# A change to a kernel

A Trainium2 kernel in raw Bass. Each change is traced through the code before it is run; then its result is given, and at the end why.

## The kernel

This version passes the check below. Parts that the changes do not touch are left out, as marked.

~~~python
import math
from contextlib import ExitStack
import numpy as np
import concourse.bass as bass
from concourse import mybir
F32 = mybir.dt.float32
F32R = mybir.dt.float32r
BF16 = mybir.dt.bfloat16
I32 = mybir.dt.int32
I16 = mybir.dt.int16
ALU = mybir.AluOpType
ACT = mybir.ActivationFunctionType
# ... lines 13 to 17 left out
KC = F // P
H = 8
DH = F // H
NT = -(-N // P)
# ... lines 22 to 52 left out
XS = 4
BLOCKS = 7
BLOCK_TILES = [NT // BLOCKS + (i < NT % BLOCKS) for i in range(BLOCKS)]
FIRST_TILE = [sum(BLOCK_TILES[:b]) for b in range(BLOCKS)]
STEPS = [(e, i) for i in range(BLOCKS) for e in range(2)] + [(e, i) for e in range(2, NX) for i in range(BLOCKS)]
RAMP = 2 * BLOCKS
SHARE = RAMP + 1
FIRST_STEP = {e: STEPS.index((e, 0)) for e in range(NX)}
LAST_STEP = {e: STEPS.index((e, BLOCKS - 1)) for e in range(NX)}
SPLIT = {FIRST_STEP[e] - 2 + m: (e, m) for e in range(2, NX) for m in range(3)}
HALVES = [[(t, min(2, FIRST_TILE[b] + BLOCK_TILES[b] - t)) for t in range(FIRST_TILE[b], FIRST_TILE[b] + BLOCK_TILES[b], 2)]
          for b in range(BLOCKS)]
NA = 16
PAIRS = [(t, min(2, NT - t)) for t in range(0, NT, 2)]
PIECES = HALVES[0] + list(zip(FIRST_TILE[1:], BLOCK_TILES[1:]))
# ... lines 68 to 71 left out
def columns(b):
    left = N - FIRST_TILE[b] * P
    return min(BLOCK_TILES[b] * P, left + left % 2)
def cut(start, size):
    return slice(start, start + size) if isinstance(start, int) else bass.ds(start, size)
def need(eng, sem, count):
    if count > 0:
        eng.wait_ge(sem, count)
# ... lines 80 to 86 left out
def program(nc, a, out):
    with ExitStack() as ctx:
# ... lines 89 to 133 left out
        FM = sb("feat_rows", [P, KC, NPAD])
        mixed = FM[:, :, :].rearrange("p c (t n) -> p t c n", n=P)
# ... lines 136 to 144 left out
        tt_all = sb("TT", [P, 2 * MC * P])
        wq_all = sb("wqkv", [P, KC * C2])
        TT = [b[:, 0:2 * MC * P].rearrange("p (c n) -> p c n", c=MC) for b in (tt_all, tt_odd)]
# ... lines 148 to 210 left out
        uflat = U[:, :, :, :].rearrange("p a m n -> p (a m n)")
        early = uflat.bitcast(I32)
        dst_rows = early[0:NG, 0:EG]
        dst_l = early[:, EG:EG + NG * EC].rearrange("p (g c) -> p g c", c=EC)
        mod_l = early[:, EG + NG * EC:EG + 2 * NG * EC].rearrange("p (g c) -> p g c", c=EC)
        row_i = early[:, 2432:2432 + P]
        first_i = early[:, 2560:2560 + NG]
        firstm_i = early[:, 2560 + NG:2560 + 2 * NG]
        prod = uflat[:, 0:KC * C2].rearrange("p (k n) -> p k n", k=KC)
        xst = [uflat[:, i * XS * F:(i + 1) * XS * F].rearrange("p (t f) -> p t f", f=F) for i in range(2)]
        d16 = ohT[1][:, :].bitcast(I16)[0:NG, 0:EG]
        ohf = [oh[i][:, :, :].rearrange("p c w -> p (c w)") for i in range(2)]
        wx = ohf[0][:, 0:KC * HW].rearrange("p (k n) -> p k n", k=KC)
        hbias = ohf[0][:, KC * HW:(KC + 1) * HW]
        wT = ohf[1][:, 0:KC * F].rearrange("p (c n) -> p c n", c=KC)
        bcolb = ohf[1][:, KC * F:KC * F + 256].rearrange("p (c m) -> p c m", c=KC)
        row_f = ohf[1][:, 1024:1024 + P]
        wpw = oT[:, 0:MC * 32].rearrange("p (c o) -> p c o", c=MC)
        S = ohf[1][:, 0:2 * XP].rearrange("p (k n) -> p k n", k=KC)
        kbuf = [U[:, i, 0, :] for i in range(2)]
        vbuf = [U[:, i, 1, :] for i in range(2)]
        qbuf = [U[:, i, 2, :] for i in range(2)]
        nspill = exr[:, :, :].rearrange("p t h -> p (t h)").bitcast(BF16)
        spill = [junk[:, :].bitcast(BF16)[:, i * 512:(i + 1) * 512] for i in range(2)]
        wrh, wrl = wr2[:, :, 0:NX], wr2[:, :, NX:2 * NX]
        bo_raw, bo_hi = wres[:, 0, :], wres[:, 1, :]
        names = ("rstd f0 inv_f0 n2 n t0 t1 t2 fsq no2 rs nf2 ff scale nb").split()
        nd = {k: nodes[:, i, :] for i, k in enumerate(names)}
        s = {}
        for names_ in (
            "x_pad x_last w_in w_mix w_ffn edge_fill edges idn consts",
            "vchain achain gchain rsq_in rsq_out",
            "wa_ready wa_mm wx_ready rng_ready rng_out rng_in d16_ready d16_out",
            "rows_in xs_ready sym_tr tr_done fs_ready proj_mm hp_ready tout",
            "cm_in cm_tr cm_red cm_mm exs_in exs_out k_mm shifted cov_mm s_copied",
            "sw_mm prod_ready var_mm baff_ready acc_init",
            "z_mm z_evac u_mm u_evac fsq_ready qk_ready eps_ready",
            "o_ready o_tr oT_ready r_mm mixed_ready no2_ready",
            "dstb_free win_tmp win_ready hte_ready z_part z_done zl_ready exp_done msg_ready",
# ... lines 250 to 256 stand in the diff
        x_part = [sem(f"x_part{i}") for i in range((NT - 1) // XT)]
        gath = [sem(f"gath{i}") for i in range(SLOTS)]
        dstl = [sem(f"dstl{i}") for i in range(2)]
        dstf = [sem(f"dstf{i}") for i in range(2)]
        x_back = [sem(f"x_back{i}") for i in range(2)]
        w_raw = [sem(f"w_raw{i}") for i in range(2)]
        def exps(par, chunks=EC):
            return b_seg[par][:, EXPS:EXPS + chunks * H].rearrange("p (c h) -> p c h", c=chunks)
        def rounds_of(t):
            if t == -1:
                return (0,), (1, 2)
            first_ = 3 * (t // 2 + 1)
            both = ((first_,), (first_ + 1,)) if t % 2 == 0 else ((first_ + 2,), ())
            return tuple(tuple(r for r in slot if r < ROUNDS) for slot in both)
        def round_of(r):
            pair, part = divmod(r, 3)
            start = 2 * pair * P
            return pair, range(2 * part, 2 * part + 2), start, min(2 * P, NPAD - start)
        def tiles_of(b):
            return range(FIRST_TILE[b], FIRST_TILE[b] + BLOCK_TILES[b])
        def outputs_of(b):
            for j in range(-(-columns(b) // P)):
                size = min(P, columns(b) - j * P)
                yield j, slice(j * P, j * P + size), bank[4 + j // 2][0:size, (j % 2) * F:(j % 2 + 1) * F]
        block = ctx.enter_context(nc.Block())
        @block.sync
        def _(sp):
            sp.wait_ge(s["x_pad"], 1)
            full = (NT - 1) * P
            for part, t in zip(x_part, range(0, NT - 1, XT)):
                sp.dma_start(x_in[:, t:t + XT, 0:F], a["x"][t * P:(t + XT) * P, :].rearrange("(t p) f -> p t f", p=P)).then_inc(part, 16)
            sp.dma_start(x_in[0:LASTN, NT - 1, 0:F], a["x"][full:N, :]).then_inc(s["x_last"], 16)
            for dst, src in (
                (wx[:, :, 0:F], a["W"].rearrange("(k p) n -> p k n", p=P)),
                (wT, a["WT"].rearrange("(c p) i -> p c i", p=P)),
                (acol[:, :], a["acol"]), (bcol[:, :], a["bcol"]),
                (hbias[:, 0:F], a["b"][None, :].broadcast_to([P, F])),
            ):
                sp.dma_start(dst, src).then_inc(s["w_in"], 16)
            sp.wait_ge(s["edge_fill"], 2)
            whole = (NG - 1) * EG
            sp.dma_start(dst_rows[0:NG - 1, :], a["dst"][0:whole].rearrange("(g e) -> g e", e=EG)).then_inc(s["edges"], 16)
            sp.dma_start(dst_rows[NG - 1:NG, 0:LASTE], a["dst"][whole:E][None, :]).then_inc(s["edges"], 16)
            sp.dma_start(dst_rows[NG - 1:NG, LASTE:EG], a["dst"][whole:whole + EG - LASTE][None, :]).then_inc(s["edges"], 16)
            for buf, lay, flat in ((src_l, "src_l", "src"), (dst_l, "dst_l", "dst")):
                sp.dma_start(buf[:, 0:NG - 1, :], a[lay]).then_inc(s["edges"], 16)
                sp.dma_start(buf[:, NG - 1, 0:REST], a[flat + "_t"]).then_inc(s["edges"], 16)
                sp.dma_start(buf[0:PART, NG - 1, REST:REST + 1], a[flat][whole + REST * P:E][:, None]).then_inc(s["edges"], 16)
# ... lines 305 to 308 left out
                (bres[:, :], a["b_res"][None, :].broadcast_to([P, F])),
            ):
                sp.dma_start(dst, src).then_inc(s["w_mix"], 16)
            for dst, src in ((fvec[:, :, :], a["fvec"]), (wr[:, :, :], a["Wr"].rearrange("(k p) e -> p k e", p=P)),
                             (brb[:, :], a["br"][None, :].broadcast_to([P, NX]))):
                sp.dma_start(dst, src).then_inc(s["w_ffn"], 16)
            def targets(g):
                edges = CHUNKS[g] * P
                need(sp, s["dstb_free"], g - 1)
                sp.dma_start(dstb[g % 2][:, 0:edges], dst16[g * EG:g * EG + edges][None, :].broadcast_to([P, edges])).then_inc(dstl[g % 2], 16)
            for t in range(NT):
                sp.wait_ge(s["hp_ready"], t + 1)
                sp.dma_start(table[t * P:(t + 1) * P, :], ACC[:, t, :]).then_inc(s["tout"], 16)
            def weights(e):
                for m, w in enumerate(("W1", "W2", "Wo")):
                    src = a[w][e:e + 1].rearrange("e (k p) f -> p (e k) f", p=P)
                    sp.dma_start(raw[e % 2][:, m], src).then_inc(w_raw[e % 2], 16)
            def rows_back(b):
                first_ = FIRST_TILE[b]
                whole_ = min(BLOCK_TILES[b], NT - 1 - first_)
                src = a["x"][first_ * P:(first_ + whole_) * P, :].rearrange("(t p) f -> p t f", p=P)
                sp.dma_start(xst[b % 2][:, 0:whole_, :], src).then_inc(x_back[b % 2], 16)
                if whole_ < BLOCK_TILES[b]:
                    sp.dma_start(xst[b % 2][0:LASTN, whole_, :], a["x"][(NT - 1) * P:N, :]).then_inc(x_back[b % 2], 16)
            for g in range(2, NG):
                if g == NT + MIX0 + 4:
                    sp.wait_ge(s["o_tr"], NT)
                    sp.wait_ge(s["no2_ready"], NT)
                    rows_back(0)
                    rows_back(1)
                targets(g)
                if g == NT + MIX0 + 4:
                    sp.wait_ge(s["u_mm"], 3 * NT)
                    sp.wait_ge(s["z_mm"], ROUNDS)
                    weights(0)
                    weights(1)
            sp.wait_ge(s["bo_clear"], 1)
            for q in range(STRIPS):
                for part in range(3):
# ... lines 348 to 354 stand in the diff
                sp.wait_ge(s["w_lo"], 3 * (e - 1))
                weights(e)
            full = (NX - 1) * BLOCKS
            for b in range(BLOCKS):
                sp.wait_ge(s["y_add"], full + b + 1)
                for t in tiles_of(b):
                    rows = min(P, N - t * P)
                    sp.dma_start(out[t * P:t * P + rows, :].rearrange("n (c f) -> n c f", c=KC), mixed[0:rows, t]).then_inc(s["out_done"], 16)
            sp.wait_ge(s["out_done"], 16 * NT)
        @block.gpsimd
        def _(pool):
            g = nc.gpsimd
            chain = Chain(pool, s["gchain"])
            g.memset(x_in[:, NT - 1, 0:F], 0.0).then_inc(s["x_pad"], 1)
            g.memset(src_l[:, NG - 1, :], 0).then_inc(s["edge_fill"], 1)
            g.memset(dst_l[:, NG - 1, :], PAD_DST).then_inc(s["edge_fill"], 1)
            g.memset(ones[:, :], 1.0).then_inc(s["consts"], 1)
            g.memset(ablk[:, :, :], 0.0).then_inc(s["consts"], 1)
            g.memset(ip[:, 1:MC + 1, :], 0.0).then_inc(s["consts"], 1)
            chain.link(g.memset(ident[:, :], 0.0))
            g.iota(row_i, pattern=[[1, P]], base=0, channel_multiplier=0).then_inc(s["consts"], 1)
            g.iota(col_i[:, :], pattern=[[0, 1]], base=0, channel_multiplier=1).then_inc(s["consts"], 1)
            g.affine_select(out=ident[:, :], in_=ident[:, :], compare_op=ALU.not_equal, fill=1.0, base=0,
                            pattern=[[-1, P]], channel_multiplier=1).then_inc(s["idn"], 1)
            g.memset(avg[:, :], 1.0 / P).then_inc(s["consts"], 1)
            g.memset(x_in[:, :, F:XP], 1.0).then_inc(s["consts"], 1)
            pool.wait_ge(s["rng_ready"], 1)
            g.dma_start(ranges.rearrange("(g c) -> g c", c=2), rng_i[:, 0:2]).then_inc(s["rng_out"], 16)
            for c in range(2):
                g.dma_start(firsts[c * NG:(c + 1) * NG][:, None], rng_i[:, 2 + c:3 + c]).then_inc(s["rng_out"], 16)
            pool.wait_ge(s["d16_ready"], 1)
            g.dma_start(dst16.rearrange("(g e) -> g e", e=EG), d16).then_inc(s["d16_out"], 16)
            pool.wait_ge(s["rng_out"], 48)
            g.dma_start(tab[:, :, :], ranges.rearrange("(a g c) -> a g c", a=1, c=2)).then_inc(s["rng_in"], 16)
            g.dma_start(first_i, firsts[None, 0:NG].broadcast_to([P, NG])).then_inc(s["rng_in"], 16)
            g.dma_start(firstm_i, firsts[None, NG:2 * NG].broadcast_to([P, NG])).then_inc(s["rng_in"], 16)
            pool.wait_ge(s["d16_out"], 16)
            for i in range(2):
                g.dma_start(dstb[i][:, :], dst16[i * EG:(i + 1) * EG][None, :].broadcast_to([P, EG])).then_inc(dstf[i], 16)
            def gather(grp):
                slot, t = grp % SLOTS, grp - LEAD - MIX0
                need(pool, s["g_free"], grp - SLOTS + 1)
                need(pool, s["seg_ready"], grp - LEAD)
                for c in range(CHUNKS[grp]):
                    if c == 5:
                        need(pool, s["hte_ready"], grp - LEAD + 2)
                    if c == 9 and 0 <= t < NT:
                        pool.wait_ge(s["u_mm"], 3 * t + 3)
                    g.indirect_dma_start(
                        out=G[slot][:, c, :], out_offset=None, in_=table[:, :],
                        in_offset=bass.IndirectOffsetOnAxis(ap=src_l[:, grp, c:c + 1], axis=0),
                    ).then_inc(gath[slot], 16)
            pool.wait_ge(s["edges"], 16 * 9)
            pool.wait_ge(s["tout"], 16 * NT)
            for grp in range(NG):
# ... lines 410 to 415 stand in the diff
            chain = Chain(act, s["achain"])
            act.wait_ge(s["rsq_in"], 1)
            A.activation(nd["t0"], nd["t1"], ACT.Sqrt).then_inc(s["rsq_out"], 1)
            act.wait_ge(s["rsq_in"], 2)
            A.activation(nd["n"], nd["n2"], ACT.Sqrt).then_inc(s["rsq_out"], 1)
            act.wait_ge(s["rsq_in"], 3)
            A.activation(nd["t1"], nd["t0"], ACT.Ln).then_inc(s["rsq_out"], 1)
            act.preload_act_table_set("natural_log_exp_and_others")
            act.wait_ge(s["wa_mm"], 1)
            A.copy(wx[:, :, F:HW], b_z[:, 0:KC * 2 * H].rearrange("p (k h) -> p k h", k=KC)).then_inc(s["wx_ready"], 1)
            A.copy(hbias[:, F:HW], b_z[:, 64:64 + 2 * H]).then_inc(s["wx_ready"], 1)
            def norm1(t):
                A.activation(x_in[:, t, 0:F], x_in[:, t, 0:F], ACT.Identity, bias=nd["nb"][:, t:t + 1], scale=nd["scale"][:, t:t + 1]).then_inc(s["xs_ready"], 1)
            act.wait_ge(s["rows_in"], 1)
            norm1(0)
            norm1(1)
            for t in range(NT):
                if t + 2 < NT:
                    norm1(t + 2)
                act.wait_ge(s["tr_done"], t + 1)
                A.copy(FM[:, :, t * P:(t + 1) * P], bank[t % 2][:, 0:F].rearrange("p (k n) -> p k n", k=KC)).then_inc(s["fs_ready"], 1)
            act.wait_ge(s["exs_in"], 1)
            A.activation(b_z[:, 0:NT * H].rearrange("p (t h) -> p t h", h=H), exr[:, :, :], ACT.Exp, bias=negc[:, 0:1]).then_inc(s["exs_out"], 1)
            act.wait_ge(s["cov_mm"], 1)
            A.copy(S[:, 0, 0:F + 1], bank[0][:, 0:F + 1]).then_inc(s["s_copied"], 1)
            act.wait_ge(s["sym_tr"], 1)
            A.copy(S[:, 1, 0:F + 1], bank[1][:, 0:F + 1]).then_inc(s["s_copied"], 1)
            def exponentials(g):
                ch, par = CHUNKS[g], g % 2
                act.wait_ge(s["zl_ready"], g + 1)
                A.activation(G[g % SLOTS][:, 0:ch, F:ROW], zed[par][:, 0:ch, :], ACT.Exp, bias=negc[:, 0:1])
                if g >= 2:
                    act.wait_ge(s["acc_done"], g - 1)
                    act.wait_ge(s["g_free"], g - 1)
                A.activation(exps(par, ch), zed[par][:, 0:ch, :], ACT.Exp, bias=negc[:, 0:1]).then_inc(s["exp_done"], 1)
            def out_features(t):
                act.wait_ge(s["o_tr"], t + 1)
                A.copy(oT[:, :], b_o[:, :]).then_inc(s["oT_ready"], 1)
                A.activation(vbuf[t % 2], qbuf[t % 2], ACT.Square, accum_out=nd["no2"][:, t:t + 1]).then_inc(s["no2_ready"], 1)
            def squares(t):
                for m in range(3):
# ... lines 457 to 459 left out
                    need(act, s["u_evac"], 3 * t + m - 1)
                    A.activation(spill[(3 * t + m) % 2], bank[m][:, :], ACT.Square, accum_out=sq3[t % 2][:, m:m + 1]).then_inc(s["u_evac"], 1)
            def epsilon(t):
                e = epsr[t % 2]
                act.wait_ge(s["fsq_ready"], t + 1)
                need(act, s["no2_ready"], t - 1)
# ... lines 466 to 479 left out
            def mixed_out(t):
                act.wait_ge(s["r_mm"], t + 1)
                A.copy(mixed[:, t], b_o[:, 0:F].rearrange("p (c n) -> p c n", c=KC)).then_inc(s["mixed_ready"], 1)
            def norms(t):
                act.wait_ge(s["ft_ready"], t + 1)
                need(act, s["nf2_ready"], t)
                A.activation(nspill[:, 0:F].rearrange("p (c n) -> p c n", c=KC), mixed[:, t], ACT.Square,
                             accum_out=nd["nf2"][:, t:t + 1]).then_inc(s["nf2_ready"], 1)
            def scaled(t):
                A.activation(mixed[:, t], mixed[:, t], ACT.Identity, scale=nd["ff"][:, t:t + 1]).then_inc(s["scaled"], 1)
            def split_weights(e, m):
                ends = ("h1_mm", KC), ("h2_mm", KC), ("y_mm", 1)
                act.wait_ge(w_raw[e % 2], 48 * (e // 2 + 1))
                if e < 2:
                    act.wait_ge(s["g_free"], NG - 3)
                else:
                    act.wait_ge(s[ends[m][0]], ends[m][1] * (LAST_STEP[e - 2] + 1))
                A.copy(ew[:, e % 2, 0, m], raw[e % 2][:, m]).then_inc(s["w_hi"], 1)
# ... lines 498 to 506 left out
            for g in range(NG):
# ... lines 508 to 541 left out
                if g == NT + MIX0 + 2:
# ... lines 543 to 545 left out
                    act.wait_ge(s["ff_ready"], 1)
                    for tt in range(FIRST_TILE[2]):
                        scaled(tt)
                if g == NT + MIX0 + 3:
                    for tt in range(FIRST_TILE[2], NT):
                        scaled(tt)
                if g == NG - 2:
                    for e in range(2):
                        for m in range(3):
                            split_weights(e, m)
# ... lines 556 to 561 left out
            def norm2(i):
                first_, n = PIECES[i]
                act.wait_ge(s["xs2_in"], i + 1)
                for t in range(first_, first_ + n):
                    A.activation(ACC[:, t, 0:F].rearrange("p (c n) -> p c n", c=KC), mixed[:, t], ACT.Identity,
                                 bias=nd["nb"][:, t:t + 1], scale=nd["rstd"][:, t:t + 1]).then_inc(s["xs2_ready"], 1)
            def features2(t, n, half):
                act.wait_ge(s["tr2_done"], t + n)
                A.copy(FRH[:, :, t * P:(t + n) * P].rearrange("p k (t n) -> p k t n", n=P),
                       bank[6 + half][:, 0:n * F].rearrange("p (t k n) -> p k t n", k=KC, n=P)).then_inc(s["frh_ready"], n)
            def softmax(b):
                act.wait_ge(s["sm_in"], b + 1)
                tiles = slice(FIRST_TILE[b], FIRST_TILE[b] + BLOCK_TILES[b])
                A.activation(gate[:, tiles, :], gate[:, tiles, :], ACT.Exp).then_inc(s["sm_out"], 1)
            def hidden(n, layer):
# ... lines 577 to 579 left out
                for m in range(KC):
                    act.wait_ge(mm, n * KC + m + 1)
                    if m == 0:
                        need(act, lo, n)
# ... lines 584 to 586 left out
                if layer == 0:
                    need(act, s["h2_mm"], (n - 1) * KC)
                else:
                    need(act, s["y_mm"], n - 1)
# ... lines 591 to 605 left out
            total = NX * BLOCKS
            for n in range(total):
# ... lines 608 to 610 left out
                if n in SPLIT:
                    split_weights(*SPLIT[n])
                if n == 0:
                    softmax(0)
                if not odd and 0 < b < BLOCKS - 1:
                    features_of(b + 1)
                if odd and b + 2 < BLOCKS:
                    rstd(b + 3)
                if odd and b + 1 < BLOCKS:
                    softmax(b + 1)
                hidden(n, 1)
                if odd and b + 2 < BLOCKS:
                    norm2(b + 3)
                if n == SHARE - 2:
                    act.wait_ge(s["gates"], BLOCKS)
                    A.copy(g3[:, :, 0:NX].bitcast(F32R), gate[:, :, :])
                    A.copy(g3[:, :, 2 * NX:3 * NX].bitcast(F32R), gate[:, :, :])
                    act.wait_ge(s["bo_in"], 16 * 3 * STRIPS)
                    A.copy(bo_hi.bitcast(F32R), bo_raw).then_inc(s["g3_hi"], 1)
                if n == SHARE:
                    act.wait_ge(s["gt_tr"], 1)
                    A.copy(gT3[:, 0:4 * P], bank[6][:, 0:4 * P])
                    A.copy(gT3[:, 4 * P:6 * P], bank[7][:, 0:2 * P])
                    A.copy(gT3[0:STRIP, 6 * P:7 * P], bank[7][0:STRIP, 2 * P:3 * P]).then_inc(s["gt_ready"], 1)
        @block.tensor
        def _(pe):
# ... lines 637 to 645 left out
            def turn(t):
                pe.wait_ge(s["xs_ready"], t + 1)
                need(pe, s["fs_ready"], t - 1)
# ... lines 649 to 651 left out
            def project(t):
                pe.wait_ge(s["fs_ready"], t + 1)
                need(pe, s["hp_ready"], t - 3)
# ... lines 655 to 710 left out
            def targets(g):
                pe.wait_ge(s["win_ready"], g + 1)
                need(pe, s["zl_ready"], g)
# ... lines 714 to 736 left out
            def sums(g):
                pe.wait_ge(s["msg_ready"], g + 1)
                need(pe, s["acc_done"], g - 1)
                sums_of(g).then_inc(s["seg_ready"], 1)
            def channels(r):
# ... lines 742 to 744 left out
                need(pe, s["z_evac"], r)
# ... lines 746 to 750 left out
            def u_rows(t):
                pe.wait_ge(s["z_evac"], 3 * (t // 2 + 1))
                need(pe, s["o_ready"], t)
                need(pe, s["u_evac"], 3 * t)
# ... lines 755 to 759 left out
            def out_features(t):
                pe.wait_ge(s["o_ready"], t + 1)
                need(pe, s["mixed_ready"], t)
# ... lines 763 to 806 left out
            def turn2(t, n, half, b):
                pe.wait_ge(s["xs2_ready"], t + n)
                need(pe, s["frl_ready"], FIRST_TILE[b])
                if half == 1:
                    need(pe, s["sm_in"], b)
# ... lines 812 to 815 left out
            def scores(b):
                pe.wait_ge(s["frl_ready"], FIRST_TILE[b] + BLOCK_TILES[b])
# ... lines 818 to 826 left out
                ins.then_inc(s["lg_mm"], 1)
# ... lines 828 to 834 left out
            def first(n):
                e, b = STEPS[n]
                cols, par = columns(b), e % 2
                start = FIRST_TILE[b] * P
# ... lines 839 to 841 left out
                need(pe, s["h1_r"], n * KC)
                for lo, hi in parts:
                    if e == 0:
                        pe.wait_ge(s["frl_ready"], -(-(start + hi) // P))
# ... lines 846 to 853 left out
            def second(n):
# ... lines 855 to 860 left out
                need(pe, s["h2_r"], n * KC)
# ... lines 862 to 867 left out
            def third(n):
# ... lines 869 to 873 left out
                need(pe, s["y_add"], n)
# ... lines 875 to 878 left out
            def gates_turned():
                flat = g3_all[:, :]
                pe.wait_ge(s["g3_in"], 1)
# ... lines 882 to 884 left out
                ins.then_inc(s["gt_tr"], 1)
            def shares(i):
                if i == 1:
                    pe.wait_ge(s["gt_ready"], 1)
                for t in range(4 * i - 4, min(4 * i, NT)):
                    need(pe, s["x2b"], t - 1)
                    row = t % STRIPS * STRIP
                    T.matmul(bank[6 + t % 2][:, 0:F], gT3[row:row + STRIP, t // STRIPS * P:(t // STRIPS + 1) * P],
                             bo_split[row:row + STRIP, :], start=True, stop=True).then_inc(s["bo_mm"], 1)
# ... lines 894 to 899 left out
            total = NX * BLOCKS
            for n in range(total):
# ... lines 902 to 904 left out
                if odd and b + 1 < BLOCKS:
                    scores(b + 1)
                if not odd and b + 1 < BLOCKS:
# ... lines 908 to 917 left out
        def _(dve):
# ... lines 919 to 1065 left out
            def window(g):
# ... lines 1067 to 1069 left out
                need(dve, s["win_ready"], g)
# ... lines 1071 to 1141 left out
            def collect(g):
                ch, par = CHUNKS[g], g % 2
                tile, more = tile_of.pop(g), more_of.pop(g)
                need(dve, s["acc_done"], g)
# ... lines 1146 to 1196 left out
            V.memset(ACC[:, NT, :], 0.0).then_inc(s["acc_init"], 1)
            dve.wait_ge(s["acc_init"], 1)
            link(V.tensor_reduce(tiny[0:LASTN, 2:3], exs[0:LASTN, NT - 1, :], AX.X, ALU.max))
            scores(1)
            window(2)
            targets_of(1)
            dve.wait_ge(s["var_mm"], 1)
            dz = b_o[:, 8:8 + 2 * MC:2]
            kz = b_o[:, 9:9 + 2 * MC:2]
            link(V.tensor_copy(baff[:, 0, :], dz))
            link(V.tensor_tensor(baff[:, 1, :], baff[:, 0, :], kz, ALU.add))
            link(V.tensor_tensor(baff[:, 0, :], baff[:, 0, :], baff[:, 0, :], ALU.mult))
            link(V.scalar_tensor_tensor(out=tiny[:, 6:12], in0=b_o[:, 0:MC], scalar=1.0 / N, in1=baff[:, 0, :], op0=ALU.mult, op1=ALU.subtract))
            link(V.tensor_scalar(tiny[:, 6:12], tiny[:, 6:12], 0.0, BN_EPS, ALU.max, ALU.add))
            V.tensor_copy(baff[:, 0, :], tiny[:, 6:12]).then_inc(s["rsq_in"], 1)
            dve.wait_ge(s["rsq_out"], 4)
            newton(tiny[:, 18:24], tiny[:, 6:12], tiny[:, 12:18])
            link(V.tensor_tensor(baff[:, 0, :], tiny[:, 18:24], mixvec[:, 0, :], ALU.mult))
            link(V.tensor_tensor(tiny[:, 12:18], baff[:, 0, :], baff[:, 1, :], ALU.mult))
            V.tensor_tensor(baff[:, 1, :], mixvec[:, 1, :], tiny[:, 12:18], ALU.subtract).then_inc(s["baff_ready"], 1)
            A2 = ATANH_MAX ** 2
            def mix(t):
                par = t % 2
                dve.wait_ge(s["u_evac"], 3 * t + 3)
                link(V.tensor_reduce(tiny[:, 0:1], sq3[par][:, :], AX.X, ALU.add))
                V.tensor_scalar(nd["fsq"][:, t:t + 1], tiny[:, 0:1], A2, None, ALU.max).then_inc(s["fsq_ready"], 1)
                link(V.tensor_reduce(ksum[:, :], kbuf[par].rearrange("p (g d) -> p g d", d=32), AX.X, ALU.add))
                V.scalar_tensor_tensor(out=qbuf[par].rearrange("p (g d) -> p g d", d=32), in0=b_q[:, :].rearrange("p (g d) -> p g d", d=32),
                                       scalar=0.0, in1=ksum[:, :, None].broadcast_to([P, 16, 32]), op0=ALU.max, op1=ALU.mult).then_inc(s["qk_ready"], 1)
            def ratio(t):
                par = t % 2
                y = b_k[:, :]
                dve.wait_ge(s["eps_ready"], t + 1)
                link(V.tensor_tensor(b_v[:, :], b_v[:, :], kbuf[par], ALU.mult))
                link(V.tensor_tensor(vbuf[par], vbuf[par], y, ALU.mult))
                link(V.scalar_tensor_tensor(out=vbuf[par], in0=vbuf[par], scalar=-2.0, in1=y, op0=ALU.add, op1=ALU.mult))
                link(V.tensor_tensor(b_v[:, :], vbuf[par], b_v[:, :], ALU.mult))
                V.scalar_tensor_tensor(out=qbuf[par], in0=b_v[:, :], scalar=-1.0, in1=qbuf[par], op0=ALU.mult, op1=ALU.mult).then_inc(s["o_ready"], 1)
            def with_bias(t):
                V.scalar_tensor_tensor(out=mixed[:, t], in0=mixed[:, t], scalar=nd["rs"][:, t:t + 1], in1=bres[:, :].rearrange("p (c n) -> p c n", c=KC),
# ... lines 1237 to 1246 stand in the diff
                V.tensor_scalar(nd["t0"][:, tiles], nd["no2"][:, tiles], MIN_NORM ** 2, None, ALU.max).then_inc(s["rsq_in"], 1)
            def scale_out(tiles):
                rs, fsq = nd["rs"][:, tiles], nd["fsq"][:, tiles]
                newton(rs, nd["t0"][:, tiles], nd["t1"][:, tiles])
                link(V.reciprocal(fsq, fsq))
                link(V.tensor_scalar(fsq, fsq, A2, None, ALU.mult))
                link(V.tensor_scalar(rs, rs, ATANH_MAX, None, ALU.mult))
                link(V.tensor_tensor(rs, rs, fsq, ALU.min))
                dve.wait_ge(s["mixed_ready"], tiles.stop)
            for g in range(1, NG):
                t = g - MIX0
                if g == NT + MIX0 + 1:
                    scale_in(slice(NA, NT))
                if g == NT + MIX0 + 2:
                    dve.wait_ge(s["nf2_ready"], NT)
                    V.tensor_scalar(nd["t0"], nd["nf2"], MIN_NORM ** 2, None, ALU.max).then_inc(s["th_in"], 1)
                if g == NG - 1:
                    link(largest_weights(g))
                    link(V.tensor_reduce(tiny[:, 0:1], mxe[:, :, :], AX.XY, ALU.max))
                    V.tensor_reduce(mx2[:, 0:1], tiny[:, 0:3], AX.X, ALU.max).then_inc(s["mx_tr"], 1)
                messages(g)
                if g == NG - 1:
                    dve.wait_ge(s["mx_mm"], 1)
                    V.tensor_reduce(mxr[0:1, :], b_hte[0:1, 0:P], AX.X, ALU.max).then_inc(s["mx_red"], 1)
                collect(g - 1)
                if g + 1 < NG:
                    scores(g + 1)
                if g + 2 < NG:
                    window(g + 2)
                if 0 <= t < NT:
                    mix(t)
                if g + 1 < NG:
                    targets_of(g + 1)
                if 0 <= t < NT:
                    ratio(t)
                if g == NA + MIX0 + 1:
                    scale_in(slice(0, NA))
                if g == NA + MIX0 + 2:
                    dve.wait_ge(s["rsq_out"], 5)
                    scale_out(slice(0, NA))
                if NA + MIX0 + 2 <= g < NA + MIX0 + 2 + NA // 2:
                    for i in range(2):
                        with_bias(2 * (g - NA - MIX0 - 2) + i)
                if g == NT + MIX0 + 1:
                    dve.wait_ge(s["w_ffn"], 48)
                    v_ = fvec[:, 4:10:5, :]
                    link(V.tensor_scalar(v_, v_, FBN_EPS, None, ALU.add))
                    V.sem_inc(s["faff_in"], 1)
                    dve.wait_ge(s["rsq_out"], 6)
                    scale_out(slice(NA, NT))
                    for tt in range(NA, NT):
                        with_bias(tt)
                    dve.wait_ge(s["faff_out"], 1)
                    scale_, bias_ = faff[:, 0:4:2, :], faff[:, 1:4:2, :]
                    newton(scale_, v_, ftmp[:, :, :])
                    link(V.tensor_tensor(scale_, scale_, fvec[:, 1:10:5, :], ALU.mult))
                    link(V.tensor_tensor(bias_, fvec[:, 0:10:5, :], fvec[:, 3:10:5, :], ALU.subtract))
                    link(V.tensor_tensor(bias_, bias_, scale_, ALU.mult))
                    V.tensor_tensor(bias_, bias_, fvec[:, 2:10:5, :], ALU.add).then_inc(s["faff_out"], 1)
                    dve.wait_ge(s["wr_hi"], 1)
                    V.tensor_tensor(wrl[:, :, :], wr[:, :, :], wrh[:, :, :].bitcast(F32), ALU.subtract).then_inc(s["wr_lo"], 1)
                if g == NT + MIX0 + 2:
                    dve.wait_ge(s["rsq_out"], 7)
                    newton(nd["ff"], nd["t0"], nd["t1"])
                    V.tensor_tensor(nd["n"], nd["t0"], nd["ff"], ALU.mult).then_inc(s["th_in"], 1)
                    dve.wait_ge(s["th_out"], 1)
                    link(V.tensor_scalar(nd["t1"], nd["t1"], MAXNORM, None, ALU.min))
                    V.tensor_tensor(nd["ff"], nd["ff"], nd["t1"], ALU.mult).then_inc(s["ff_ready"], 1)
                if g == NT + MIX0 + 3:
                    add_rows(0)
            def split_weights(e, m):
                dve.wait_ge(s["w_hi"], 3 * e + m + 1)
                V.tensor_tensor(ew[:, e % 2, 1, m], raw[e % 2][:, m], ew[:, e % 2, 0, m].bitcast(F32), ALU.subtract).then_inc(s["w_lo"], 1)
            split_weights(0, 0)
            add_rows(1)
            dve.wait_ge(s["mx_mm"], 2)
            link(V.tensor_scalar(guard[:, :], b_hte[:, 256:257], GAT_EPS, 1e-37, ALU.mult, ALU.max))
            collect(NG - 1)
            dve.wait_ge(s["acc_done"], NG)
            dve.drain()
            def weights_of(tiles):
                link(V.tensor_scalar(winv[:, tiles, :], ACC[:, tiles, F:ROW], guard[:, 0:1], None, ALU.add))
                V.reciprocal(winv[:, tiles, :], winv[:, tiles, :]).then_inc(s["winv_ready"], 1)
            weights_of(slice(0, BLOCK_TILES[0]))
            def node_rows(i):
                first_, n = PIECES[i]
                ts = slice(first_, first_ + n)
                b = max(i - 1, 0)
                dve.wait_ge(s["winv_ready"], min(b, 1) + 1)
# ... lines 1336 to 1342 stand in the diff
                cols = slice(first_, first_ + n)
                for t in range(first_, first_ + n):
                    ins = V.bn_stats(stats[:, t, :], mixed[:, t])
                link(ins)
                for t in range(first_, first_ + n):
                    ins = V.bn_aggr(mv[:, t, :], stats[:, t, :])
                link(ins)
                V.tensor_scalar(nd["t1"][:, cols], mv[:, cols, 1], LN_EPS, None, ALU.add).then_inc(s["rstd_in"], 1)
            def rstd(i):
                first_, n = PIECES[i]
                cols = slice(first_, first_ + n)
                dve.wait_ge(s["rstd_out"], i + 1)
                newton(nd["rstd"][:, cols], nd["t1"][:, cols], nd["t2"][:, cols])
                V.scalar_tensor_tensor(out=nd["nb"][:, cols], in0=mv[:, cols, 0], scalar=-1.0, in1=nd["rstd"][:, cols],
                                       op0=ALU.mult, op1=ALU.mult).then_inc(s["xs2_in"], 1)
            def rest_rows(t, n, half):
                dve.wait_ge(s["frh_ready"], t + n)
                rows = slice(t * P, (t + n) * P)
                V.tensor_tensor(FRL[:, :, rows].rearrange("p k (t n) -> p k t n", n=P), bank[6 + half][:, 0:n * F].rearrange("p (t k n) -> p k t n", k=KC, n=P),
                                FRH[:, :, rows].bitcast(F32).rearrange("p k (t n) -> p k t n", n=P), ALU.subtract).then_inc(s["frl_ready"], n)
            def softmax_in(b):
                n = BLOCK_TILES[b]
                g_ = gate[:, FIRST_TILE[b]:FIRST_TILE[b] + n, :]
                dve.wait_ge(s["lg_mm"], b + 1)
                link(V.tensor_reduce(g_, bank[7][:, 0:n * 2 * NX].rearrange("p (t h e) -> p t e h", h=2, e=NX), AX.X, ALU.add))
                link(V.tensor_tensor(g_, g_, brb[:, None, :].broadcast_to([P, n, NX]), ALU.add))
                link(V.tensor_reduce(gred[:, 0:n], g_, AX.X, ALU.max))
                V.tensor_tensor(g_, g_, gred[:, 0:n, None].broadcast_to([P, n, NX]), ALU.subtract).then_inc(s["sm_in"], 1)
            def softmax_out(b):
                n = BLOCK_TILES[b]
                g_ = gate[:, FIRST_TILE[b]:FIRST_TILE[b] + n, :]
                dve.wait_ge(s["sm_out"], b + 1)
                link(V.tensor_reduce(gred[:, 0:n], g_, AX.X, ALU.add))
                link(V.reciprocal(gred[:, 0:n], gred[:, 0:n]))
                link(V.tensor_tensor(g_, g_, gred[:, 0:n, None].broadcast_to([P, n, NX]), ALU.mult))
                V.sem_inc(s["gates"], 1)
            def rest_of(n, layer):
                cols, par = columns(STEPS[n][1]), n % 2
                dve.wait_ge(s[f"h{layer + 1}_hi"], n + 1)
                V.tensor_tensor(hidl[layer][par][:, :, 0:cols], hid[layer][:, :, 0:cols], hidh[layer][par][:, :, 0:cols].bitcast(F32),
                                ALU.subtract).then_inc(s[f"h{layer + 1}_lo"], 1)
            def add_outputs(n):
                e, b = STEPS[n]
                dve.wait_ge(s["y_mm"], n + 1)
                need(dve, s["y_add"], n)
                for j, nodes_, y in outputs_of(b):
                    t = FIRST_TILE[b] + j
                    rows = nodes_.stop - nodes_.start
                    m = mixed[0:rows, t]
                    ins = V.scalar_tensor_tensor(out=m, in0=y.rearrange("p (c n) -> p c n", c=KC), scalar=gate[0:rows, t, e:e + 1], in1=m,
                                                 op0=ALU.mult, op1=ALU.add)
                ins.then_inc(s["y_add"], 1)
            def split_gates():
                dve.wait_ge(s["g3_hi"], 1)
                V.memset(g3[:, :, 3 * NX:STRIP], 0.0)
                V.tensor_tensor(g3[:, :, NX:2 * NX], gate[:, :, :], g3[:, :, 0:NX], ALU.subtract)
                link(V.tensor_scalar(bo_hi, bo_hi, keep[:, 0:1], None, ALU.mult))
                V.scalar_tensor_tensor(out=bo_split, in0=bo_raw, scalar=low[:, 0:1], in1=bo_hi, op0=ALU.mult, op1=ALU.add).then_inc(s["g3_in"], 1)
            def add_shares(i):
                dve.wait_ge(s["y_add"], SHARE + i)
                for t in range(4 * i - 4, min(4 * i, NT)):
                    dve.wait_ge(s["bo_mm"], t + 1)
                    V.tensor_tensor(mixed[:, t], mixed[:, t], bank[6 + t % 2][:, 0:F].rearrange("p (c n) -> p c n", c=KC), ALU.add).then_inc(s["x2b"], 1)
                dve.wait_ge(s["x2b"], min(4 * i, NT))
            def rest_rows_of(b):
                for half, (t, n) in enumerate(HALVES[b]):
                    rest_rows(t, n, half)
            node_rows(0)
            statistics(0)
            node_rows(1)
            rstd(0)
            statistics(1)
            split_weights(0, 1)
            rstd(1)
            rest_rows(*HALVES[0][0], 0)
            weights_of(slice(BLOCK_TILES[0], NT))
            rest_rows(*HALVES[0][1], 1)
            split_weights(1, 0)
            node_rows(2)
            statistics(2)
            rest_of(0, 0)
            rstd(2)
            softmax_in(0)
            split_weights(0, 2)
            rest_rows_of(1)
            total = NX * BLOCKS
            for n in range(total):
                b, odd = divmod(n, 2)
                if n + 1 < total:
                    rest_of(n + 1, 0)
                if n == 0:
                    softmax_out(0)
                if n < 2:
                    split_weights(1, n + 1)
                if n in SPLIT:
                    split_weights(*SPLIT[n])
                if not odd and 0 < b < BLOCKS - 1:
                    rest_rows_of(b + 1)
                if odd and b + 2 < BLOCKS:
                    rstd(b + 3)
                if odd and b + 1 < BLOCKS:
                    softmax_in(b + 1)
                rest_of(n, 1)
                if odd and b + 1 < BLOCKS:
                    softmax_out(b + 1)
# ... lines 1448 to 1454 stand in the diff
                    split_gates()
                if SHARE < n < SHARE + 8:
                    add_shares(n - SHARE)
            add_outputs(total - 1)
def _layout(i):
    def g(name):
        return np.asarray(i[name])
    def cols(v):
        return v.reshape(NX, KC, P).transpose(2, 0, 1).reshape(P, NX * KC)
    def chunked(v):
        return v.reshape((2, 4, 3, 32) + v.shape[1:]).swapaxes(1, 2).swapaxes(0, 1)
    def per_partition(v):
        return chunked(v).reshape(MC, P).T
    whole = (NG - 1) * EG
    tail = {k + "_t": g(k)[whole:whole + LASTE // P * P].reshape(LASTE // P, P).T for k in ("src", "dst")}
    arrays = {
        **tail,
        "x": g("x"), "src": g("src"), "dst": g("dst"),
        "src_l": g("src")[:whole].reshape(NG - 1, EC, P).transpose(2, 0, 1),
        "dst_l": g("dst")[:whole].reshape(NG - 1, EC, P).transpose(2, 0, 1),
        "W": g("L0_gnn_W"), "WT": g("L0_gnn_W").T, "b": g("L0_gnn_b"), "bcol": g("L0_gnn_b").reshape(KC, P).T,
        "acol": np.concatenate([g("L0_gnn_a_src").reshape(KC, P).T, g("L0_gnn_a_trg").reshape(KC, P).T], axis=1),
        "wqkv": chunked(g("L0_mix_w_qkv")[:, :, 2]).reshape(C2, F).T,
        "wpw": g("L0_mix_w_pw")[:, :, 0].reshape(2, 4, 3, 32, 32).transpose(1, 4, 2, 0, 3).reshape(P, MC, 32),
        "mixvec": np.stack([per_partition(g("L0_mix_bn_gamma")), per_partition(g("L0_mix_bn_beta")),
                            per_partition(g("L0_mix_w_dw")[:, 0, 2])], axis=1),
        "wres": g("L0_mix_w_res")[:, :, 0].T, "b_res": g("L0_mix_b_res"),
        "fvec": np.stack([cols(g("L0_ffn_" + n)) for n in ("b1", "g1", "be1", "m1", "v1", "b2", "g2", "be2", "m2", "v2")], axis=1),
        "W1": g("L0_ffn_W1"), "W2": g("L0_ffn_W2"), "Wo": g("L0_ffn_Wo"),
        "Wr": g("L0_ffn_Wr"), "br": g("L0_ffn_br"), "bo": g("L0_ffn_bo"),
    }
    return {k: np.ascontiguousarray(v) for k, v in arrays.items()}
def kernel(**inputs):
    import concourse.bacc as bacc
    from concourse.bass_utils import run_bass_kernel_spmd
    nc = bacc.Bacc("TRN2", target_bir_lowering=False, num_devices=1)
    arrays = _layout(inputs)
    args = {k: nc.dram_tensor(f"in_{k}", v.shape, mybir.dt.from_np(v.dtype), kind="ExternalInput").ap() for k, v in arrays.items()}
    out = nc.dram_tensor("out", (N, F), F32, kind="ExternalOutput").ap()
    program(nc, args, out)
    r = run_bass_kernel_spmd(nc, [{f"in_{k}": v for k, v in arrays.items()}], core_ids=[0])
    return r.results[0]["out"]
~~~

## The check

Each version is built for the chip and then run in the instruction-level simulator with its race detector on. The run must end, and the outputs must be finite and agree with the reference within bounds. A version can fail by a data race, a semaphore race, a deadlock, NaN or inf, wrong values, a read of memory that it has not written, or a refusal by the build. The simulator fills memory that was never written with NaN and refuses most reads of bytes that still belong to an earlier tile.

## Change 1, to the kernel above

~~~diff
--- before.py
+++ after.py
@@ -250,7 +250,7 @@
             "seg_ready acc_done g_free xoT xhte xoh xseg",
             "ft_ready nf2_ready th_in th_out m_ready faff_in faff_out wr_hi wr_lo",
             "mx_tr mx_red mx_mm winv_ready weighed rstd_in rstd_out xs2_in xs2_ready tr2_done",
-            "frh_ready frl_ready lg_mm sm_in sm_out gates g3_hi g3_in gt_tr gt_ready bo_clear bo_in bo_mm x2b ff_ready scaled rows_added",
+            "frh_ready frl_ready lg_mm sm_in sm_out gates g3_hi g3_in gt_tr gt_ready bo_clear bo_in bo_mm x2b ff_ready scaled rows_added rows_late",
             "w_hi w_lo h1_mm h1_r h1_hi h1_lo h2_mm h2_r h2_hi h2_lo y_mm y_add out_done",
         ):
             s.update({k: sem(k) for k in names_.split()})
@@ -348,7 +348,8 @@
                     row = q * STRIP + part * NX
                     sp.dma_start(bo_raw[row:row + NX, :], a["bo"]).then_inc(s["bo_in"], 16)
             for b in range(2, BLOCKS):
-                sp.wait_ge(s["rows_added"], b - 1)
+                sp.wait_ge(s["rows_added"], min(b - 1, 2))
+                need(sp, s["rows_late"], b - 3)
                 rows_back(b)
             for e in range(2, NX):
                 sp.wait_ge(s["w_hi"], 3 * (e - 1))
@@ -410,6 +411,13 @@
                 gather(grp)
             pool.wait_ge(s["r_mm"], NT)
             g.memset(bo_raw, 0.0).then_inc(s["bo_clear"], 1)
+            pool.wait_ge(s["scaled"], NT)
+            for b in range(2, BLOCKS):
+                n = BLOCK_TILES[b]
+                partial = FIRST_TILE[b] + n == NT
+                m = mixed[:, FIRST_TILE[b]:FIRST_TILE[b] + n]
+                pool.wait_ge(x_back[b % 2], 16 * (b // 2 + 1 + partial))
+                g.tensor_tensor(m, m, xst[b % 2][:, 0:n, :].rearrange("p t (c n) -> p t c n", c=KC), ALU.add).then_inc(s["rows_late"], 1)
         @block.scalar
         def _(act):
             A = nc.scalar
@@ -1237,10 +1245,9 @@
                                        op0=ALU.mult, op1=ALU.add).then_inc(s["ft_ready"], 1)
             def add_rows(b):
                 n = BLOCK_TILES[b]
-                partial = FIRST_TILE[b] + n == NT
                 m = mixed[:, FIRST_TILE[b]:FIRST_TILE[b] + n]
                 dve.wait_ge(s["scaled"], FIRST_TILE[b] + n)
-                dve.wait_ge(x_back[b % 2], 16 * (b // 2 + 1 + partial))
+                dve.wait_ge(x_back[b], 16)
                 V.tensor_tensor(m, m, xst[b % 2][:, 0:n, :].rearrange("p t (c n) -> p t c n", c=KC), ALU.add).then_inc(s["rows_added"], 1)
             def scale_in(tiles):
                 dve.wait_ge(s["no2_ready"], tiles.stop)
@@ -1336,7 +1343,8 @@
                 y = ACC[:, ts, 0:F].rearrange("p t (h d) -> p t h d", h=H)
                 link(V.tensor_tensor(y, y, winv[:, ts, :][:, :, :, None].broadcast_to([P, n, H, DH]), ALU.mult))
                 m = mixed[:, ts]
-                dve.wait_ge(s["rows_added"], b + 1)
+                dve.wait_ge(s["rows_added"], min(b + 1, 2))
+                need(dve, s["rows_late"], b - 1)
                 link(V.tensor_tensor(m, m, ACC[:, ts, 0:F].rearrange("p t (c n) -> p t c n", c=KC), ALU.add))
             def statistics(i):
                 first_, n = PIECES[i]
@@ -1448,7 +1456,6 @@
                 if n >= 1:
                     add_outputs(n - 1)
                 if not odd and b + 2 < BLOCKS:
-                    add_rows(b + 2)
                     node_rows(b + 3)
                     statistics(b + 3)
                 if n == SHARE - 1:
~~~

### Trace

1. The hunks, in the diff's order.
- Hunk 1 adds the semaphore `rows_late`.
- Hunk 2 (sync): the wait before `rows_back(b)`, b = 2..6, becomes `rows_added >= min(b-1, 2)` plus `rows_late >= b-3`. It touches the refill of `xst[b % 2]` and `x_back`.
- Hunk 3 (GpSimd): after the `bo_raw` memset, a wait `scaled >= NT`, then five `tensor_tensor` adds of `xst[b % 2]` into `mixed` for blocks 2..6. Each waits on `x_back[b % 2]` and increments `rows_late`.
- Hunk 4 (vector `add_rows`): `partial` goes, and the wait becomes `x_back[b] >= 16`.
- Hunk 5 (`node_rows`): waits `rows_added >= min(b+1, 2)` and `rows_late >= b-1`.
- Hunk 6: `add_rows(b + 2)` leaves the vector step loop, along with its `scaled` and `x_back` waits and its `rows_added` increments.

2. Constants. N and XS-related sizes other than `XS = 4` are left out. `BLOCKS = 7`, and `shares(i)` for i = 1..7 covers tiles up to 28, so NT is at most 28. `NA = 16`. Blocks hold at most 4 tiles, which fits `xst`. Only b = 6 has `partial = 1`.

3. Hunk 4. `add_rows` is now called only with b = 0 (at `g == NT + MIX0 + 3`) and b = 1 (after `split_weights(0, 0)`). The old counts were 16*(0+1+0) = 16 for both, on `x_back[0]` and `x_back[1]`. The new line gives the same semaphore and the same count. `rows_added` ends at 2, and every new wait on it is capped at 2.

4. Sync refills by hand. Is `xst[b % 2]` overwritten while its reader runs?
- b=2: `rows_added >= 1`, so `add_rows(0)` has read `xst[0]`; `need` with -1 is skipped.
- b=3: `rows_added >= 2`, so `add_rows(1)` has read `xst[1]`.
- b=4: `rows_late >= 1`, which is the GpSimd add of block 2, the reader of `xst[0]`.
- b=5: `rows_late >= 2`, block 3, `xst[1]`.
- b=6: `rows_late >= 3`, block 4, `xst[0]`.
The increments sit on the reading instructions, and only GpSimd raises `rows_late`. Each refill follows the previous reader of its buffer.

5. GpSimd waits on `x_back`. `x_back[0]` reaches 16, 32 and 48 for b = 0, 2, 4, then 80 for b = 6, which issues two DMAs. `x_back[1]` reaches 16, 32, 48. The waits are b=2: 32, b=3: 32, b=4: 48, b=5: 48, b=6: 16*(3+1+1) = 80. Could a later DMA fill an earlier count? The Trainium skill, "DMA: Bandwidth & Descriptors", warns that two DMAs in flight on one semaphore can make up each other's count. Here `rows_back(4)` issues only after the add that waited for 32 has completed, and likewise for 5 and 6; `rows_back(2)` issues after `add_rows(0)`, which waited for 16. For b = 6 the wait is for the sum of both DMAs. No count is ambiguous.

6. Rows of the partial tile. The b=6 add reads all partitions of `xst[0][:, 0:n]`, while the last DMA writes only `0:LASTN` of slot `whole_`. BLOCK_TILES is non-increasing, so block 0 has at least as many tiles, all whole, and `rows_back(0)` wrote that slot on every partition. The stale rows are finite and land in pad nodes, and the output DMA stores only `rows = min(P, N - t * P)`.

7. Prior writers of `mixed` for blocks 2..6. The order is `mixed_out` (ACT), `with_bias` (vector, `ft_ready`), `norms` (ACT, waits on `ft_ready`), then `scaled` (ACT, after `ff_ready`, which follows `nf2_ready >= NT`). `scaled` increments once per tile, FIRST_TILE[2] times at one g and the rest at the next, for a total of NT. `pool.wait_ge(s["scaled"], NT)` therefore covers every earlier access, and it is at least as strict as the removed wait of `FIRST_TILE[b] + n`. NT is the final value of that semaphore.

8. Later users of `mixed`. PIECES has two halves of block 0, then piece i is block i-1, matching `b = max(i - 1, 0)`. `node_rows(0)` and `node_rows(1)` need `rows_added >= 1`, and `node_rows(2)` needs 2. `node_rows(3)` (block 2) needs `rows_late >= 1`, `node_rows(5)` needs 3, and `node_rows(7)` (block 6, n = 8) needs 5, the total. `statistics`, `norm2`, `add_outputs` and `add_shares` for a block all come after its `node_rows`. Vector work running meanwhile touches lower blocks, which are disjoint tile columns of `FM`. The five GpSimd adds write disjoint tiles from one another, so the lack of a barrier between Pool instructions exposes no read of a neighbour's output. The preceding memset writes `bo_raw`, a view of `wres`, which the adds do not touch.

9. Does the removed block take along an order for `U`? `xst` is a view of `U`, shared with `kbuf`, `vbuf` and `qbuf`. Those uses end before `rows_back(0)` through `o_tr` and `no2_ready >= NT`. A later vector user of `U` that relied on following `add_rows(6)` in order does not appear in the printed lines. The allocations of `hid`, `g3` and `gT3` are left out. Any vector instruction after `node_rows(7)` is still ordered behind `rows_late >= 5`, at the same program position where `add_rows(6)` stood.

10. Deadlock. GpSimd reaches its adds after all gathers, `r_mm >= NT` and `bo_clear`. Sync needs `bo_clear` before the refill loop, and it is raised ahead of the new `scaled` wait. `scaled >= NT` comes from ACT at `g == NT + MIX0 + 3`, which needs nothing behind the new code. The chain then runs `add_rows(0)`, `rows_back(2)`, add 2, `rows_back(4)`, add 4, `rows_back(6)`, add 6, and likewise from `add_rows(1)` through 3 and 5. Sync's b=3 trip waits for `add_rows(1)`, which needs `w_hi >= 1` from ACT at `g == NG - 2`; its weights were issued earlier in sync's stream. No link waits on a `node_rows` call, so no cycle forms.

11. Legality. The new `g.tensor_tensor` has fp32 SBUF operands only (`FM` comes from `sb`; `U` is a DMA target, so SBUF), with no PSUM. The output is `[P, n, KC, P]`, a partition dim plus three strided free dims, the same access pattern the vector add used. All operands start at partition 0. The Trainium skill, "GPSIMD Engine Reference", describes an fp32 `TENSOR_TENSOR` add on this engine, with each core on its own 16 partitions; on a limit to free dims there the Trainium skill does not say. Contention with DVE on the shared port only costs time. The semaphore total grows by one: roughly 110 named plus the lists, against the 256 on the core, of which some are reserved. The sum is the same fp32 add.

12. Weighing. No fault is certain on any schedule. The riskiest new access is the GpSimd read-modify-write of `mixed`, closed before by `pool.wait_ge(s["scaled"], NT)` and after by `need(dve, s["rows_late"], b - 1)`. The `xst` reuse is closed by `need(sp, s["rows_late"], b - 3)`. What remains is a possible build objection to the operand shape or the semaphore count. The version should pass.

Verdict before the run: it passes the check (chance of passing: 85 in 100).

### Result

The version failed with a data race.

~~~text
RaceCondition: Single-core race (core 0)
READ(TT) without proper synchronization with prior op WRITE(TT) that updates w_raw0 to 96, but this READ only waited on w_raw0 >= 48. The prior op is SDMA packets on HWDGE queue of SP (qSPDynamicHW) engines 0,1,2,3,4,5,6,7,8,9,10,11,12,13,14,15 (#110 on engine 0).
Prior Instruction I-235 :  SP DMACopy out=[dt.float32@TT_set+1024:[[1536, 128], [256, 2], [1, 256]]] in=[dt.float32@in_Wo_set+131072:[[256, 128], [32768, 2], [1, 256]]] queue=qSPDynamicHW mode=Copy oob_is_err=True cce_op=AluOpType.bypass single_packet=False ant_dge_precooked=True  update:S[w_raw0]+=16
Current Instruction I-17331 : DVE TensorTensor wait:S[w_hi]>=3 out=[dt.float32r@ew_set+2560:[[6144, 128], [1, 512]]] in=[dt.float32@TT_set+1024:[[1536, 128], [1, 512]], dt.float32@ew_set+1024:[[6144, 128], [1, 512]]] op=AluOpType.subtract  update:S[w_lo]++1
~~~

## Trying a fix

The message names the DVE read of `raw[0][:, 2]` in `split_weights(0, 2)` and the DMA of `Wo` at offset 131072, expert 2, from `weights(2)`. It lifts `w_raw0` from 48 to 96; the read is covered only for 48, so the refill may overwrite it. Sync waits `w_lo >= 3`, but the vector order is (0, 0), (0, 1), (1, 0), then (0, 2): three counts leave the last reader out. Formerly the b = 6 trip waited `rows_added >= 5`, reached by `add_rows(4)` at n = 4, behind (0, 2). `min(b - 1, 2)` with `rows_late` removed that order. A repair must make sync wait for four increments at e = 2. Expert 3's six cover both experts, and later experts split in order. Mending the count keeps the vector order.

~~~diff
--- before.py
+++ after.py
@@ -354,5 +354,5 @@
             for e in range(2, NX):
                 sp.wait_ge(s["w_hi"], 3 * (e - 1))
-                sp.wait_ge(s["w_lo"], 3 * (e - 1))
+                sp.wait_ge(s["w_lo"], max(3 * (e - 1), 4))
                 weights(e)
             full = (NX - 1) * BLOCKS
~~~

At e = 2 the fourth `w_lo` increment belongs to `split_weights(0, 2)` itself, so `weights(2)` follows the read; later counts are unchanged. No deadlock is expected: the vector stream reaches that split with expert 0's weights and block 0 and 1 rows, none of which needs `weights(2)`. Extra `w_lo` increments follow the counted ones on one engine. The remaining risk is another order formerly carried by `rows_added`, perhaps in left-out lines; the printed uses look closed. Chance of passing: 86 in 100.

The patched version passed the check.

The run confirms that the fault is gone and no second one shows; the patched version was not run on a chip. It cures the fault, changing the wait at e = 2 alone and keeping the whole change; `weights(2)` gives up overlap with `split_weights(0, 2)`. "A repair must make sync wait for four increments" is too strong: moving that split ahead of `split_weights(1, 0)` would serve. The `Wo` load adds only 16. The list of what the vector stream needs to reach that split leaves out `split_weights(1, 0)`, which comes earlier and needs expert 1's weights; sync issues those before `weights(2)` too.

## Why change 1 failed

By the code, a count covers a read only if the increments counted must include that read's own or one ordered behind it. Before the change `rows_added >= 3`, at the b = 4 trip, already sufficed: `add_rows(2)` runs at n = 0, behind `split_weights(0, 2)`.

A chip would be exposed too (not run): if the DMA lands first, the low part of expert 0's `Wo` is formed from expert 2's data.

The trace in hindsight. Step 4 tested the weakened sync wait against one question only: "Is `xst[b % 2]` overwritten while its reader runs?" Its answer holds, but `rows_added` guarded more than `xst`. Step 9 asked what order the removed block carried, but only "for `U`" and for later vector instructions. No step visited what sync issues after the refill loop: `weights(e)`, behind `w_hi` and `w_lo`.

Listing the printed `split_weights` calls of the vector engine against that count would have found the fault before the run.

Step 12's "What remains is a possible build objection" is false: the missing order lies between two lines that the change did not edit. Step 11's "roughly 110 named" semaphores is a miscount: the printed names add up to 124 with `rows_late`, which has no bearing on the result.

To carry over. When a wait is lowered or moved to another semaphore, check everything that the waiting engine issues later, DMAs included, against the earlier readers and writers of the bytes it touches. For each counting wait left to guard them, list the increments in program order to see which of those accesses must have ended when the count is reached.
